# A change to a kernel

A Trainium2 kernel in raw Bass. Each change is traced through the code before it is run; then its result is given, and at the end why.

## The inputs

From the reference program:

~~~python
kernel_name = 'mk_vit_tower_d1_tok_img768_r4_e442e7'
~~~

The reference program's inputs, by name, type and shape:

~~~text
x: float32 [64, 3, 224, 224]
L0_tok_W: float32 [192, 768]
L0_tok_b: float32 [192]
L0_attn_qkv_w: float32 [576, 192]
L0_attn_qkv_b: float32 [576]
L0_attn_ln_g: float32 [192]
L0_attn_ln_b: float32 [192]
L0_ffn_W1: float32 [8, 768, 192]
L0_ffn_b1: float32 [8, 768]
L0_ffn_W2: float32 [8, 192, 768]
L0_ffn_b2: float32 [8, 192]
L0_ffn_Wr1: float32 [192, 192]
L0_ffn_br1: float32 [192]
L0_ffn_Wr2: float32 [8, 192]
L0_ffn_br2: float32 [8]
~~~

## The kernel

This version passes the check below. Parts that the changes do not touch are left out, as marked.

~~~python
from contextlib import ExitStack
import concourse.bass as bass
from concourse import mybir
F32 = mybir.dt.float32
F16 = mybir.dt.float16
BF16 = mybir.dt.bfloat16
U32 = mybir.dt.uint32
ALU = mybir.AluOpType
ACT = mybir.ActivationFunctionType
AX = mybir.AxisListType
P = 128
IMAGES = 64
TOKENS = 196
DIM = 192
HI = DIM - P
PATCH_DIM = 768
PCH = PATCH_DIM // P
HEADS = 12
HEAD_DIM = 16
HG = 4
GROUPS = HEADS // HG
ROWS = 2 * HEAD_DIM
HALF = TOKENS // 2
PAIR = 2
PAIRS = IMAGES // PAIR
COLS = PAIR * TOKENS
TILES = PAIR * 2
STEPS = GROUPS * PAIR
ALL_STEPS = PAIRS * STEPS
BETA = 0.2
EPS = 1e-5
SCALE = HEAD_DIM ** -0.5
PW = TOKENS + 2
# ... lines 34 to 39 stand in the diff
UNITS = FCH // 2
GT = 256
GTILES = GT // P
FGROUPS = IMAGES * TOKENS // GT
EU = EXPERTS * UNITS
LAG = 2
MID = 4
def wait(eng, sem, value):
    if not isinstance(value, int) or value > 0:
        eng.wait_ge(sem, value)
class Step:
    def __init__(self, body, kk, ahead):
        k = kk + ahead
        self.s = body * BODY_STEPS + k
        self.pair = body * BODY_PAIRS + k // STEPS
        self.there = not isinstance(body, int) or 0 <= self.s < ALL_STEPS
        self.q = (k // STEPS) % 2
        self.odd = k % 2
        self.group = k % GROUPS
        self.image = (k // GROUPS) % PAIR
        self.first = k % STEPS == 0
        self.before = body + (k // STEPS) // 2
class Pair:
    def __init__(self, body, kk, ahead):
        k = kk // STEPS + ahead
        self.u = body * BODY_PAIRS + k
        self.there = not isinstance(body, int) or 0 <= self.u < PAIRS
        self.q = k % 2
        self.before = body + k // 2
def run_bodies(eng, step):
    step(0, -1)
    for kk in range(BODY_STEPS):
        step(0, kk)
# ... lines 73 to 79 stand in the diff
    ctx = ExitStack()
    with ctx:
        def sb(name, shape, dt=F32):
            return ctx.enter_context(nc.sbuf_tensor(name, shape, dt))
        def ps(name, shape, dt=F32):
# ... lines 85 to 87 left out
        wtok = sb("wtok", [P, PCH, DIM])
        wqk_a = sb("wqk_a", [P, 2 * GROUPS, P])
        wqk_b = sb("wqk_b", [HI, 2 * GROUPS, P])
        wv_a = sb("wv_a", [P, DIM])
        wv_b = sb("wv_b", [HI, DIM])
        btok = sb("btok", [HALF, DIM])
        bqk = sb("bqk", [P, 2 * GROUPS])
        bq_scaled = sb("bq_scaled", [P, GROUPS])
        bv = sb("bv", [HALF, DIM])
        lnc = sb("lnc", [P, 4])
        rowc = sb("rowc", [P, 2 + HG])
        ident = sb("ident", [P, P])
        ident16 = sb("ident16", [P, P], BF16)
        max_sel = sb("max_sel", [P, HG, HALF], BF16)
        minus_half = sb("minus_half", [HALF, TILES])
        one_eps = sb("one_eps", [HALF, TILES])
        eps_sq = sb("eps_sq", [HALF, TILES])
        spacer = sb("spacer", [HALF, 1])
        x_buf = [sb(f"x_buf{i}", [P, PCH, COLS]) for i in range(2)]
# ... lines 107 to 111 left out
        xn = sb("xn", [HALF, TILES, DIM])
        xt_a = sb("xt_a", [P, COLS])
        xt_b = sb("xt_b", [HI, COLS])
        padded = sb("padded", [P, 2 * GROUPS * PAIR, PW])
# ... lines 116 to 133 left out
        p_bank = [ps(f"p_bank{i}", [P, 512]) for i in range(2)]
# ... lines 135 to 138 left out
        x_in = [sem(f"x_in{i}") for i in range(2)]
        p_ready = [sem(f"p_ready{i}") for i in range(2)]
# ... lines 141 to 146 left out
        xn_ready = sem("xn_ready")
        xt_a_ready = sem("xt_a_ready")
        xt_b_ready = sem("xt_b_ready")
        v_ready = sem("v_ready")
        padded_ready = sem("padded_ready")
        beside_ready = sem("beside_ready")
        qk_ready = sem("qk_ready")
# ... lines 154 to 162 left out
        max_rows_ready = sem("max_rows_ready")
        t_ready = sem("t_ready")
        probs_ready = sem("probs_ready")
        o_ready = sem("o_ready")
# ... lines 167 to 174 left out
        USES = 6
# ... lines 176 to 178 left out
        def _(sp):
            for dst, src in LOADS:
                sp.dma_start(dst[:], src).then_inc(weights_in, 16)
            def load_x(pr):
                if pr.there:
                    wait(sp, p_ready[1], USES * (pr.u - 2) + 1)
                    sp.dma_start(x_buf[pr.q][:], x_t[bass.ds(pr.u, 1)].rearrange("o p c n -> (o p) c n")
                                 ).then_inc(x_in[pr.q], 16)
            def stack(pr, which):
                if pr.there:
                    sp.wait_ge(lo_ready, 2 * pr.u + which + 1)
                    dst = (q_stack, k_stack)[which][pr.q]
                    tiles = slice(which * GROUPS * PAIR, (which + 1) * GROUPS * PAIR)
                    order = ((qk_hi, qk_lo, qk_hi, qk_lo), (qk_hi, qk_hi, qk_lo, qk_lo))[which]
                    for r, part in enumerate(order):
                        for hh in range(HG):
                            sp.dma_start(dst[32 * r:32 * r + 32, hh::HG, :],
                                         part[32 * hh:32 * hh + 32, tiles, :].rearrange("p (g i) n -> p g (i n)",
                                                                                      i=PAIR)
                                         ).then_inc((q_stacked, k_stacked)[which], 16)
            def rows(dram, pr):
                return dram[bass.ds(pr.u, 1)].rearrange("o c p e -> p (o c) e")
            def store_h(pr):
                if pr.there:
                    sp.wait_ge(h_ready, 2 * pr.u + 2)
                    sp.dma_start(rows(h_dram, pr), h_buf[:]).then_inc(h_stored, 16)
            def store_att(pr):
                if pr.there:
                    sp.wait_ge(att_ready, (pr.u + 1) * STEPS)
                    sp.dma_start(rows(att_dram, pr), att[pr.q][:]).then_inc(att_stored[pr.q], 16)
            def step(body, kk):
                k = kk % STEPS
                if kk == -1:
                    load_x(Pair(0, 0, 0))
                    load_x(Pair(0, 0, 1))
                    store_h(Pair(0, 0, 0))
# ... lines 215 to 228 stand in the diff
            for i in range(2):
                sp.wait_ge(att_stored[i], 16 * PAIRS // 2)
        @block.tensor
# ... lines 232 to 285 stand in the diff
                    pe.wait_ge(max_rows_ready, min(st.s + 3, ALL_STEPS) if isinstance(st.s, int) else st.s + 3)
                    wait(pe, att_ready, st.s)
                    for u in range(2):
                        last = nc.tensor.transpose(m_bank[0:HALF, u * P:(u + 1) * P],
                                                   mixed[st.odd][:, u * HALF:(u + 1) * HALF], ident[:])
                    last.then_inc(back_ready, 1)
# ... lines 292 to 303 stand in the diff
                            last = nc.tensor.matmul(s_bank[hh % 2][0:HALF, u, 0:TOKENS],
# ... lines 305 to 314 stand in the diff
                            out = t_bank[hh % 2][0:HALF, v, 0:TOKENS]
                            nc.tensor.matmul(out, k_stack[st.q][:, head, head_cols(st, v)],
                                             q_stack[st.q][:, head, head_cols(st)], start=True, stop=False)
                            last = nc.tensor.matmul(out, max_sel[:, hh, :],
                                                    max_rows[st.odd][:].rearrange("p u n -> p (u n)"),
                                                    start=False, stop=True)
                        last.then_inc(t_ready, 1)
            def mix(st):
                if st.there:
                    pe.wait_ge(probs_ready, HG * (st.s + 1))
                    if st.first:
                        pe.wait_ge(v_ready, PAIR * (st.pair + 1))
                    wait(pe, mixed_ready, st.s)
                    for v in range(2):
                        for hh in range(HG):
                            last = nc.tensor.matmul(o_bank[32 * hh:32 * hh + 32, 0:TOKENS],
                                                    v_buf[st.q][:, 2 * st.image + v, HG * st.group + hh, :],
                                                    probs[st.odd][:, hh, v, :], start=(v == 0), stop=(v == 1))
                    last.then_inc(o_ready, 1)
            def transpose_max(st):
                if st.there:
                    pe.wait_ge(max_parts_ready, st.s + 1)
                    wait(pe, att_ready, st.s - 2)
                    for u in range(2):
# ... lines 339 to 369 stand in the diff
            for i in range(2):
                nc.vector.memset(v_buf[i][:], 0.0).then_inc(consts_set, 1)
                nc.vector.memset(max_parts[i][:], 0.0).then_inc(consts_set, 1)
            nc.vector.memset(padded[:], 0.0).then_inc(consts_set, 1)
# ... lines 374 to 379 left out
            dve.wait_ge(weights_in, 16 * len(LOADS))
            for hh in range(HG):
                nc.vector.tensor_copy(max_sel[:, hh, :], rowc[:, 2 + hh:3 + hh].to_broadcast([P, HALF])
                                      ).then_inc(consts_set, 1)
# ... lines 384 to 395 stand in the diff
                    nc.vector.tensor_copy(parts[:, :, :, 0], row_max[st.odd][:]).then_inc(max_hi_ready, 1)
                    dve.wait_ge(max_hi_ready, st.s + 1)
                    nc.vector.tensor_tensor(parts[:, :, :, 1], row_max[st.odd][:], parts[:, :, :, 0], ALU.subtract
                                            ).then_inc(max_parts_ready, 1)
            def normalise(st):
                if st.there:
                    dve.wait_ge(back_ready, st.s + 1)
                    wait(dve, att_ready, st.s)
                    if st.first:
                        wait(dve, att_stored[st.q], 16 * st.before)
                    nc.vector.reciprocal(recip[:], back_tr[:, :, :, HEAD_DIM:HEAD_DIM + 1]).then_inc(recip_ready, 1)
                    dve.wait_ge(recip_ready, st.s + 1)
                    width = HG * HEAD_DIM
                    out = att[st.q][:, 2 * st.image:2 * st.image + 2, st.group * width:(st.group + 1) * width]
                    nc.vector.tensor_tensor(out.rearrange("p u (h d) -> p u h d", h=HG),
                                            back_tr[:, :, :, 0:HEAD_DIM],
                                            recip[:].to_broadcast([HALF, 2, HG, HEAD_DIM]), ALU.mult
                                            ).then_inc(att_ready, 1)
            def take_h(pr, half):
                if pr.there:
                    dve.wait_ge(p_ready[half], USES * pr.u + 1)
                    if half == 0:
                        wait(dve, h_stored, 16 * pr.u)
                        wait(dve, xn_ready, pr.u)
                    h2 = h_buf[:, 2 * half:2 * half + 2, :]
                    nc.vector.tensor_tensor(h2, p_bank[half][0:HALF, 0:2 * DIM].rearrange("p (c e) -> p c e", c=2),
                                            btok[:].unsqueeze(1).to_broadcast([HALF, 2, DIM]), ALU.add
                                            ).then_inc(h_ready, 1)
                    dve.wait_ge(h_ready, 2 * pr.u + half + 1)
                    for c in (2 * half, 2 * half + 1):
                        nc.vector.bn_stats(stats[:, c, :], h_buf[:, c, :]).then_inc(stats_ready, 1)
                    if half == 1:
                        dve.wait_ge(stats_ready, TILES * (pr.u + 1))
                        wait(dve, rstd_ready, pr.u)
                        nc.vector.memset(spacer[:], 0.0)
                        for c in range(TILES):
                            nc.vector.bn_aggr(meanvar[:, c, :], stats[:, c, :]).then_inc(meanvar_ready, 1)
            def layernorm(pr):
                if pr.there:
                    dve.wait_ge(rstd_ready, pr.u + 1)
                    wait(dve, xt_b_ready, pr.u)
                    for c in range(TILES):
                        ins = nc.vector.tensor_scalar(xn[:, c, :], h_buf[:, c, :], meanvar[:, c, 0:1], rstd[:, c:c + 1],
                                                      ALU.subtract, ALU.mult)
                    ins.then_inc(xn_ready, 1)
            def take_xt_a(pr):
                if pr.there:
                    dve.wait_ge(p_ready[0], USES * pr.u + 2)
                    nc.vector.tensor_scalar(xt_a[:], p_bank[0][:, 0:COLS], lnc[:, 0:1], lnc[:, 1:2], ALU.mult, ALU.add
                                            ).then_inc(xt_a_ready, 1)
            def take_v(pr):
# ... lines 447 to 453 stand in the diff
                            bv[:].rearrange("p (h d) -> p h d", h=HEADS).unsqueeze(1)
                            .to_broadcast([HALF, 2, HEADS, HEAD_DIM]), ALU.add).then_inc(v_ready, 1)
            def add_tilde(pr, which):
                if pr.there:
                    tiles = slice(which * GROUPS * PAIR, (which + 1) * GROUPS * PAIR)
                    dve.wait_ge(beside_ready, 2 * pr.u + which + 1)
                    wait(dve, lo_ready, 2 * pr.u + which - 1)
# ... lines 461 to 500 stand in the diff
            def copy_mixed(st):
                if st.there:
                    act.wait_ge(o_ready, st.s + 1)
                    wait(act, back_ready, st.s - 1)
                    nc.scalar.copy(mixed[st.odd][:], o_bank[:, 0:TOKENS]).then_inc(mixed_ready, 1)
            def copy_max_rows(st):
                if st.there:
                    act.wait_ge(max_tr_ready, st.s + 1)
                    wait(act, t_ready, HG * (st.s - 1))
                    nc.scalar.copy(max_rows[st.odd][:], max_tr[:, :, 0:HALF]).then_inc(max_rows_ready, 1)
            def take_xt_b(pr):
                if pr.there:
# ... lines 513 to 557 stand in the diff
            pool.wait_ge(consts_set, CONSTS)
            def inverse_deviation(pr):
                if pr.there:
                    pool.wait_ge(meanvar_ready, TILES * (pr.u + 1))
# ... lines 562 to 567 left out
                    wait(pool, xn_ready, pr.u)
                    nc.gpsimd.tensor_tensor(rstd[:], var_eps[1][:], minus_half[:], ALU.pow).then_inc(rstd_ready, 1)
            def add_beside(pr, which):
                if pr.there:
                    tiles = slice(which * GROUPS * PAIR, (which + 1) * GROUPS * PAIR)
                    pool.wait_ge(padded_ready, 2 * GROUPS * pr.u + GROUPS * (which + 1))
                    wait(pool, qk_ready, 2 * pr.u + which - 1)
                    nc.gpsimd.tensor_tensor(beside[:, tiles, :], padded[:, tiles, 0:TOKENS], padded[:, tiles, 2:PW],
                                            ALU.add).then_inc(beside_ready, 1)
# ... lines 577 to 582 stand in the diff
                                            ).then_inc(lo_ready, 1)
            def step(body, kk):
                k = kk % STEPS
                if kk == -1:
                    first = Pair(0, 0, 0)
                    inverse_deviation(first)
                    add_beside(first, 0)
                    add_beside(first, 1)
# ... lines 591 to 602 stand in the diff
                 ident_in, b1_parts, out):
    ctx = ExitStack()
    with ctx:
        def sb(name, shape, dt=F32):
# ... lines 607 to 614 left out
        w1l_b = sb("w1l_b", [HI + 3, EXPERTS, HIDDEN], BF16)
        w2h = sb("w2h", [P, EXPERTS, FCH, DIM], BF16)
        w2l = sb("w2l", [P, EXPERTS, FCH, DIM], BF16)
        stage_a = [sb(f"stage_a{i}", [P, HIDDEN]) for i in range(2)]
        stage_b = [sb(f"stage_b{i}", [P, HIDDEN]) for i in range(2)]
        stage_2 = [sb(f"stage_2{i}", [P, FCH, DIM]) for i in range(2)]
# ... lines 621 to 623 left out
        r1_a = sb("r1_a", [P, DIM])
        r1_b = sb("r1_b", [HI, DIM])
# ... lines 626 to 631 left out
        ident = sb("ident2", [P, P])
# ... lines 633 to 642 left out
        xn = sb("xn2", [P, GTILES, 2, P])
# ... lines 644 to 683 left out
        xn_ready = sem("xn_ready2")
# ... lines 685 to 705 left out
        YU = 1 + EXPERTS
# ... lines 707 to 721 left out
        def _(sp):
            sp.dma_start(b1_rows[:], b1).then_inc(b1_in, 16)
            for dst, src in SMALL:
                sp.dma_start(dst[:], src).then_inc(small_in, 16)
# ... lines 726 to 743 left out
            sp.dma_start(w1l_b[HI:HI + 3].rearrange("r e f -> r (e f)"), b1_parts).then_inc(bias_in, 16)
# ... lines 745 to 758 left out
        def _(pe):
            pe.wait_ge(small_in, 16 * len(SMALL))
            pe.wait_ge(bias_in, 16)
            def transpose_x(body, q):
                g = 2 * body + q
                if in_range(g):
                    pe.wait_ge(xn_ready, g + 1)
                    wait(pe, routed, ROUTE_OPS * (g - 1) + 1)
                    for b in range(2):
                        for j in range(GTILES):
                            last = nc.tensor.transpose(x_bank[:, b, j * P:(j + 1) * P], xn[:, j, b, :], ident[:])
                    last.then_inc(xt_ps_ready, 1)
            def router_hidden(body, q):
                g = 2 * body + q
                if in_range(g):
                    pe.wait_ge(xt_ready, g + 1)
                    wait(pe, gate_t_ready, g)
                    for b, (f0, nf) in enumerate(((0, P), (P, HI))):
                        nc.tensor.matmul(r_bank[0:nf, b, :], r1_a[:, f0:f0 + nf], xt[:, 0, :], start=True, stop=False)
                        last = nc.tensor.matmul(r_bank[0:nf, b, :], r1_b[:, f0:f0 + nf], xt[0:HI, 1, :], start=False,
                                                stop=True)
                    last.then_inc(r1_ready, 1)
            def router_scores(body, q):
                g = 2 * body + q
                if in_range(g):
                    pe.wait_ge(rh_ready, 2 * (g + 1))
                    pe.wait_ge(xh_ready, 3 * (g + 1))
                    for j in range(GTILES):
# ... lines 787 to 789 left out
                        last = nc.tensor.matmul(x_bank[:, 0, j * 8:(j + 1) * 8], rh[0:HI, 1, cols], r2_b[:],
                                                start=False, stop=True)
                    last.then_inc(score_ps_ready, 1)
            def transpose_gates(body, q):
                g = 2 * body + q
                if in_range(g):
                    pe.wait_ge(gate_ready, g + 1)
                    for j in range(GTILES):
                        last = nc.tensor.transpose(r_bank[0:EXPERTS, 0, j * P:(j + 1) * P], gate[q][:, j, :], ident[:])
                    last.then_inc(gate_ps_ready, 1)
            def gated_bias(g, q):
                pe.wait_ge(gate_t_ready, g + 1)
                use, bank = YU * g, y_bank[q * YU % 2]
                wait(pe, ye_taken, use - 1)
                for j in range(GTILES):
                    last = nc.tensor.matmul(bank[:, j, 0:DIM], gate_t[:, j * P:(j + 1) * P], b2_sb[:], start=True,
                                            stop=True)
                last.then_inc(ye_ready, 1)
            def hidden(g, q, n):
# ... lines 809 to 816 left out
                for c in range(2):
# ... lines 818 to 823 left out
                    last = nc.tensor.matmul(o, w1l_b[:, e, f], xe[q][:], start=False, stop=True)
                last.then_inc(mid_ready, 1)
            def project(g, q, n):
                e, c0 = n // UNITS, 2 * (n % UNITS)
                use, bank = YU * g + 1 + e, y_bank[(q * YU + 1 + e) % 2]
# ... lines 829 to 831 left out
                for j in range(GTILES):
                    cols = slice(j * P, (j + 1) * P)
                    for c in range(2):
                        first = n % UNITS == 0 and c == 0 and j == 0
# ... lines 836 to 841 left out
                        last = nc.tensor.matmul(o, ml[n % MID][:, c, cols], w2h[:, e, c0 + c, :], start=False,
                                                stop=end, skip_group_check=True)
                last.then_inc(mixed_in, 1)
# ... lines 845 to 871 left out
        def _(dve):
            def b1_split_op(ins, n):
                ins.then_inc(b1_parts_ready, 1)
# ... lines 875 to 881 left out
            for i in range(2):
                nc.vector.memset(xe[i][HI:HI + 3, :], 1.0).then_inc(consts_set, 1)
# ... lines 884 to 903 left out
            def layernorm(body, q):
                g = 2 * body + q
                if in_range(g):
                    dve.wait_ge(rstd_ready, g + 1)
                    wait(dve, xt_ps_ready, g)
                    for j in range(GTILES):
                        for b, f0, c0, nf in ((0, 0, 0, P), (1, P, 0, HI), (1, P, HI, HI)):
                            last = nc.vector.tensor_scalar(xn[:, j, b, c0:c0 + nf], y_buf[q][:, j, f0:f0 + nf],
                                                           meanvar[:, j, 0:1], rstd[:, j:j + 1],
                                                           ALU.subtract, ALU.mult)
                    last.then_inc(xn_ready, 1)
            def split_x(body, q):
                g = 2 * body + q
                if in_range(g):
# ... lines 918 to 922 left out
                    nc.vector.tensor_tensor(low, xt[HI:P, 1, :], low, ALU.subtract).then_inc(xl_ready, 1)
# ... lines 924 to 968 left out
            def take_expert(g, q, e):
                dve.wait_ge(ye_ready, YU * g + 2 + e)
                dve.wait_ge(ye_taken, YU * g + 1 + e)
                for j in range(GTILES):
                    last = nc.vector.scalar_tensor_tensor(acc[q][:, j, :], y_bank[(q * YU + 1 + e) % 2][:, j, 0:DIM],
                                                          gate[q][:, j, e:e + 1], acc[q][:, j, :], ALU.mult, ALU.add)
                last.then_inc(ye_taken, 1)
            def take_low(g, n):
                dve.wait_ge(mh_ready, EU * g + n + 1)
                wait(dve, mixed_in, EU * g + n - MID + 1)
                nc.vector.scalar_tensor_tensor(ml[n % MID][:], mid_bank[n % MID][:], 0.0, mh[n % MID][:],
                                               ALU.max, ALU.subtract).then_inc(ml_ready, 1)
# ... lines 981 to 1010 left out
        def _(act):
# ... lines 1012 to 1018 left out
            def take_xt(body, q):
                g = 2 * body + q
                if in_range(g):
# ... lines 1022 to 1028 left out
                    nc.scalar.copy(xe[q][0:HI, :], x_bank[0:HI, 1, :]).then_inc(xh_ready, 1)
# ... lines 1030 to 1037 left out
            def exponentials(body, q):
                g = 2 * body + q
                if in_range(g):
                    act.wait_ge(routed, ROUTE_OPS * g + 5)
                    nc.scalar.activation(expd[:], less_top[:], ACT.Exp).then_inc(expd_ready, 1)
# ... lines 1043 to 1048 left out
            def take_high(g, n):
                act.wait_ge(mid_ready, EU * g + n + 1)
                wait(act, mixed_in, EU * g + n - MID + 1)
                nc.scalar.activation(mh[n % MID][:], mid_bank[n % MID][:], ACT.Relu).then_inc(mh_ready, 1)
# ... lines 1053 to 1075 left out
        def _(pool):
# ... lines 1077 to 1083 left out
            def inverse_deviation(body, q):
                g = 2 * body + q
                if in_range(g):
# ... lines 1087 to 1089 left out
                    wait(pool, xn_ready, g)
# ... lines 1091 to 1107 left out
def layout(x, L0_tok_W, L0_tok_b, L0_attn_qkv_w, L0_attn_qkv_b, L0_attn_ln_g, L0_attn_ln_b, L0_ffn_W1, L0_ffn_b1,
# ... lines 1109 to 1123 left out
    for hh in range(HG):
# ... lines 1125 to 1129 left out
    return {
# ... lines 1131 to 1140 left out
        "br1": np.stack([br1[:P], np.tile(br1[P:], 2)], axis=1),
# ... lines 1142 to 1160 left out
~~~

## The check

Each version is built for the chip and then run in the instruction-level simulator with its race detector on. The run must end, and the outputs must be finite and agree with the reference within bounds. A version can fail by a data race, a semaphore race, a deadlock, NaN or inf, wrong values, a read of memory that it has not written, or a refusal by the build. The simulator fills memory that was never written with NaN and refuses most reads of bytes that still belong to an earlier tile.

## Change 1, to the kernel above

~~~diff
--- before.py
+++ after.py
@@ -34,6 +34,7 @@
 BODY_PAIRS = 2
 BODY_STEPS = BODY_PAIRS * STEPS
 BODIES = PAIRS // BODY_PAIRS
+DRAIN = 3
 EXPERTS = 8
 HIDDEN = 768
 FCH = HIDDEN // P
@@ -73,7 +74,7 @@
     with eng.Fori(1, BODIES - 1) as body:
         for kk in range(BODY_STEPS):
             step(body, kk)
-    for kk in range(BODY_STEPS + 2):
+    for kk in range(BODY_STEPS + DRAIN):
         step(BODIES - 1, kk)
 def attention_phase(nc, x_t, w_tok, w_qk_a, w_qk_b, w_v_a, w_v_b, b_tok, b_qk, b_v, ln_cols, row_consts, ident_in,
                     h_dram, att_dram):
@@ -215,14 +216,14 @@
                     stack(Pair(0, 0, 0), 0)
                     stack(Pair(0, 0, 0), 1)
                     store_h(Pair(0, 0, 1))
+                elif k == 0:
+                    load_x(Pair(body, kk, 2))
                 elif k == 1:
-                    load_x(Pair(body, kk, 2))
+                    stack(Pair(body, kk, 1), 0)
+                    stack(Pair(body, kk, 1), 1)
+                elif k == 2:
                     store_att(Pair(body, kk, -1))
-                elif k == 2:
-                    stack(Pair(body, kk, 1), 0)
-                elif k == 3:
-                    stack(Pair(body, kk, 1), 1)
-                elif k == 5:
+                elif k == 4:
                     store_h(Pair(body, kk, 2))
             run_bodies(sp, step)
             sp.wait_ge(h_stored, 16 * PAIRS)
@@ -232,54 +233,52 @@
         def _(pe):
             pe.wait_ge(weights_in, 16 * len(LOADS))
             pe.wait_ge(consts_set, CONSTS)
-            def project_patches(pr, half):
-                if pr.there:
-                    if half == 0:
-                        pe.wait_ge(x_in[pr.q], 16 * (pr.before + 1))
-                    wait(pe, padded_ready, USES * (pr.u - 1) + 5 + half)
-                    for c in range(2):
-                        t0 = (2 * half + c) * HALF
-                        for f in range(PCH):
-                            last = nc.tensor.matmul(p_bank[half][0:HALF, c * DIM:(c + 1) * DIM],
-                                                    x_buf[pr.q][:, f, t0:t0 + HALF], wtok[:, f, :],
-                                                    start=(f == 0), stop=(f == PCH - 1))
-                    last.then_inc(p_ready[half], 1)
+            def project_patches(pr, half, c):
+                if pr.there:
+                    if c == 0:
+                        if half == 0:
+                            pe.wait_ge(x_in[pr.q], 16 * (pr.before + 1))
+                        wait(pe, v_ready, PAIR * (pr.u - 1) + half + 1)
+                    t0 = (2 * half + c) * HALF
+                    for f in range(PCH):
+                        ins = nc.tensor.matmul(p_bank[half][0:HALF, c * DIM:(c + 1) * DIM],
+                                               x_buf[pr.q][:, f, t0:t0 + HALF], wtok[:, f, :],
+                                               start=(f == 0), stop=(f == PCH - 1))
+                    if c == 1:
+                        ins.then_inc(p_ready[half], 1)
             def claim(pr, n):
                 if 2 <= n < 4:
                     pe.wait_ge((xt_a_ready, xt_b_ready)[n - 2], pr.u + 1)
-                elif 4 <= n < 6:
-                    pe.wait_ge(v_ready, PAIR * pr.u + n - 3)
-                elif n >= 6:
-                    pe.wait_ge(padded_ready, USES * pr.u + n - 5)
+                elif n >= 4:
+                    pe.wait_ge(padded_ready, 2 * GROUPS * pr.u + n - 3)
                 return p_bank[n % 2], p_ready[n % 2]
-            def transpose_xn(pr):
-                if pr.there:
-                    pe.wait_ge(xn_ready, pr.u + 1)
-                    for n, (f0, nf) in enumerate(((0, P), (P, HI))):
-                        bank, ready = claim(pr, n)
-                        for c in range(TILES):
-                            last = nc.tensor.transpose(bank[0:nf, c * HALF:(c + 1) * HALF], xn[:, c, f0:f0 + nf],
-                                                       ident[0:HALF, 0:HALF])
-                        last.then_inc(ready, 1)
-            def project_v(pr):
-                if pr.there:
-                    pe.wait_ge(xt_a_ready, pr.u + 1)
-                    pe.wait_ge(xt_b_ready, pr.u + 1)
-                    for im in range(PAIR):
-                        bank, ready = claim(pr, 2 + im)
-                        for c in range(2):
-                            t0 = (2 * im + c) * HALF
-                            out = bank[0:HALF, c * DIM:(c + 1) * DIM]
-                            nc.tensor.matmul(out, xt_a[:, t0:t0 + HALF], wv_a[:], start=True, stop=False)
-                            last = nc.tensor.matmul(out, xt_b[:, t0:t0 + HALF], wv_b[:], start=False, stop=True)
-                        last.then_inc(ready, 1)
-            def project_qk(pr, which):
-                if pr.there:
-                    for i in range(which * GROUPS, (which + 1) * GROUPS):
-                        bank, ready = claim(pr, 4 + i)
-                        nc.tensor.matmul(bank[:, 0:COLS], wqk_a[:, i, :], xt_a[:], start=True, stop=False)
-                        nc.tensor.matmul(bank[:, 0:COLS], wqk_b[:, i, :], xt_b[:], start=False, stop=True
-                                         ).then_inc(ready, 1)
+            def transpose_xn(pr, n):
+                if pr.there:
+                    if n == 0:
+                        pe.wait_ge(xn_ready, pr.u + 1)
+                    f0, nf = ((0, P), (P, HI))[n]
+                    bank, ready = claim(pr, n)
+                    for c in range(TILES):
+                        last = nc.tensor.transpose(bank[0:nf, c * HALF:(c + 1) * HALF], xn[:, c, f0:f0 + nf],
+                                                   ident[0:HALF, 0:HALF])
+                    last.then_inc(ready, 1)
+            def project_qk(pr, i):
+                if pr.there:
+                    if i == 0:
+                        pe.wait_ge(xt_b_ready, pr.u + 1)
+                    bank, ready = claim(pr, 2 + i)
+                    nc.tensor.matmul(bank[:, 0:COLS], wqk_a[:, i, :], xt_a[:], start=True, stop=False)
+                    nc.tensor.matmul(bank[:, 0:COLS], wqk_b[:, i, :], xt_b[:], start=False, stop=True
+                                     ).then_inc(ready, 1)
+            def project_v(pr, im):
+                if pr.there:
+                    bank, ready = claim(pr, 2 + 2 * GROUPS + im)
+                    for c in range(2):
+                        t0 = (2 * im + c) * HALF
+                        out = bank[0:HALF, c * DIM:(c + 1) * DIM]
+                        nc.tensor.matmul(out, xt_a[:, t0:t0 + HALF], wv_a[:], start=True, stop=False)
+                        last = nc.tensor.matmul(out, xt_b[:, t0:t0 + HALF], wv_b[:], start=False, stop=True)
+                    last.then_inc(ready, 1)
             def transpose_back(st):
                 if st.there:
                     pe.wait_ge(mixed_ready, st.s + 1)
@@ -292,12 +291,12 @@
             def head_cols(st, u=None):
                 t0 = st.image * TOKENS + (0 if u is None else u * HALF)
                 return slice(t0, t0 + (TOKENS if u is None else HALF))
-            def scores(st):
+            def scores(st, heads):
                 if st.there:
-                    if st.first:
+                    if st.first and heads[0] == 0:
                         pe.wait_ge(q_stacked, (st.pair + 1) * STACKED)
                         pe.wait_ge(k_stacked, (st.pair + 1) * STACKED)
-                    for hh in range(HG):
+                    for hh in heads:
                         head = HG * st.group + hh
                         wait(pe, max_ready, HG * st.s + hh - 1)
                         for u in range(2):
@@ -305,10 +304,11 @@
                                                     q_stack[st.q][:, head, head_cols(st, u)],
                                                     k_stack[st.q][:, head, head_cols(st)], start=True, stop=True)
                         last.then_inc(s_ready, 1)
-            def scores_less_max(st):
+            def scores_less_max(st, heads):
                 if st.there:
-                    pe.wait_ge(max_rows_ready, st.s + 1)
-                    for hh in range(HG):
+                    if heads[0] == 0:
+                        pe.wait_ge(max_rows_ready, st.s + 1)
+                    for hh in heads:
                         head = HG * st.group + hh
                         wait(pe, probs_ready, HG * st.s + hh - 1)
                         for v in range(2):
@@ -339,31 +339,62 @@
                         last = nc.tensor.transpose(max_tr[:, u, 0:HALF], max_parts[st.odd][:, u, :],
                                                    ident16[0:HALF, 0:HALF])
                     last.then_inc(max_tr_ready, 1)
+            def before_max(body, kk):
+                k = kk % STEPS
+                if k == 0:
+                    project_qk(Pair(body, kk, 1), 3)
+                    project_qk(Pair(body, kk, 1), 4)
+                elif k == 1:
+                    project_v(Pair(body, kk, 1), 0)
+                elif k == 2:
+                    project_patches(Pair(body, kk, 2), 0, 1)
+                elif k == 3:
+                    project_patches(Pair(body, kk, 2), 1, 1)
+                elif k == 4:
+                    transpose_xn(Pair(body, kk, 2), 0)
+                elif k == 5:
+                    project_qk(Pair(body, kk, 2), 0)
+            def after_max(body, kk):
+                k = kk % STEPS
+                if k == 0:
+                    project_qk(Pair(body, kk, 1), 5)
+                elif k == 1:
+                    project_v(Pair(body, kk, 1), 1)
+                    project_patches(Pair(body, kk, 2), 0, 0)
+                elif k == 2:
+                    project_patches(Pair(body, kk, 2), 1, 0)
+                elif k == 4:
+                    transpose_xn(Pair(body, kk, 2), 1)
+                elif k == 5:
+                    project_qk(Pair(body, kk, 2), 1)
+                    project_qk(Pair(body, kk, 2), 2)
+            def fill_pipeline():
+                for u in range(2):
+                    pr = Pair(0, 0, u)
+                    for half in range(2):
+                        for c in range(2):
+                            project_patches(pr, half, c)
+                    transpose_xn(pr, 0)
+                    transpose_xn(pr, 1)
+                    for i in range((2 - u) * GROUPS):
+                        project_qk(pr, i)
+                    if u == 0:
+                        project_v(pr, 0)
+                        project_v(pr, 1)
             def step(body, kk):
-                k = kk % STEPS
+                if kk == -1:
+                    fill_pipeline()
                 transpose_back(Step(body, kk, -2))
-                if kk == -1:
-                    first = Pair(0, 0, 0)
-                    project_patches(first, 0)
-                    project_patches(first, 1)
-                    transpose_xn(first)
-                    project_v(first)
-                    project_qk(first, 0)
-                    project_qk(first, 1)
-                    project_patches(Pair(0, 0, 1), 0)
-                    project_patches(Pair(0, 0, 1), 1)
-                scores(Step(body, kk, 1))
-                scores_less_max(Step(body, kk, 0))
+                scores(Step(body, kk, 1), (0, 1))
+                scores_less_max(Step(body, kk, 0), (0, 1))
                 mix(Step(body, kk, -1))
+                scores(Step(body, kk, 1), (2, 3))
+                scores_less_max(Step(body, kk, 0), (2, 3))
                 if kk >= 0:
-                    if k == 0:
-                        transpose_xn(Pair(body, kk, 1))
-                        project_v(Pair(body, kk, 1))
-                    elif k in (1, 2):
-                        project_qk(Pair(body, kk, 1), k - 1)
-                    elif k in (4, 5):
-                        project_patches(Pair(body, kk, 2), k - 4)
+                    before_max(body, kk)
                 transpose_max(Step(body, kk, 1))
+                if kk >= 0:
+                    after_max(body, kk)
             run_bodies(pe, step)
         @block.vector
         def _(dve):
@@ -384,12 +415,14 @@
             nc.vector.tensor_scalar(bq_scaled[:], bqk[:, 0:GROUPS], rowc[:, 0:1], None, ALU.mult
                                     ).then_inc(consts_set, 1)
             nc.vector.tensor_copy(ident16[:], ident[:]).then_inc(consts_set, 1)
-            def row_maxima(st):
+            def row_maxima(st, heads):
                 if st.there:
-                    for hh in range(HG):
+                    for hh in heads:
                         dve.wait_ge(s_ready, HG * st.s + hh + 1)
                         nc.vector.reduce_max(row_max[st.odd][:, :, hh:hh + 1], s_bank[hh % 2][0:HALF, :, 0:TOKENS],
                                              AX.X).then_inc(max_ready, 1)
+            def split_maxima(st):
+                if st.there:
                     dve.wait_ge(max_ready, HG * (st.s + 1))
                     wait(dve, max_tr_ready, st.s - 1)
                     parts = max_parts[st.odd][:].rearrange("p u (h r) -> p u h r", h=HG)
@@ -447,7 +480,7 @@
                 if pr.there:
                     wait(dve, o_ready, STEPS * (pr.u - 1))
                     for im in range(PAIR):
-                        dve.wait_ge(p_ready[im], USES * pr.u + 3)
+                        dve.wait_ge(p_ready[im], USES * pr.u + USES)
                         out = v_buf[pr.q][:, 2 * im:2 * im + 2, :, 0:HEAD_DIM]
                         nc.vector.tensor_tensor(
                             out, p_bank[im][0:HALF, 0:2 * DIM].rearrange("p (c h d) -> p c h d", c=2, h=HEADS),
@@ -461,40 +494,47 @@
                     nc.vector.scalar_tensor_tensor(qk[:, tiles, :], beside[:, tiles, :], rowc[:, 1:2],
                                                    padded[:, tiles, 1:TOKENS + 1], ALU.mult, ALU.add
                                                    ).then_inc(qk_ready, 1)
+            def fill_pipeline():
+                for u in range(2):
+                    pr = Pair(0, 0, u)
+                    take_h(pr, 0)
+                    take_h(pr, 1)
+                    layernorm(pr)
+                    take_xt_a(pr)
+                    if u == 0:
+                        add_tilde(pr, 0)
+                        add_tilde(pr, 1)
+                        take_v(pr)
             def step(body, kk):
                 k = kk % STEPS
                 if kk == -1:
-                    first, second = Pair(0, 0, 0), Pair(0, 0, 1)
-                    take_h(first, 0)
-                    take_h(first, 1)
-                    layernorm(first)
-                    take_xt_a(first)
-                    take_v(first)
-                    add_tilde(first, 0)
-                    add_tilde(first, 1)
-                    take_h(second, 0)
-                    take_h(second, 1)
-                row_maxima(Step(body, kk, 1))
-                if kk >= 0 and k == 0:
-                    layernorm(Pair(body, kk, 1))
+                    fill_pipeline()
+                row_maxima(Step(body, kk, 1), (0, 1))
                 normalise(Step(body, kk, -2))
+                if kk >= 0 and k == 4:
+                    layernorm(Pair(body, kk, 2))
+                row_maxima(Step(body, kk, 1), (2, 3))
+                split_maxima(Step(body, kk, 1))
                 if kk >= 0:
                     if k == 0:
-                        take_xt_a(Pair(body, kk, 1))
+                        add_tilde(Pair(body, kk, 1), 0)
+                    elif k == 1:
                         take_v(Pair(body, kk, 1))
+                        add_tilde(Pair(body, kk, 1), 1)
                     elif k in (2, 3):
-                        add_tilde(Pair(body, kk, 1), k - 2)
-                    elif k in (4, 5):
-                        take_h(Pair(body, kk, 2), k - 4)
+                        take_h(Pair(body, kk, 2), k - 2)
+                    elif k == 4:
+                        take_xt_a(Pair(body, kk, 2))
             run_bodies(dve, step)
         @block.scalar
         def _(act):
             act.wait_ge(weights_in, 16 * len(LOADS))
             act.wait_ge(consts_set, CONSTS)
-            def exponentials(st):
+            def exponentials(st, heads):
                 if st.there:
-                    wait(act, o_ready, st.s - 1)
-                    for hh in range(HG):
+                    if heads[0] == 0:
+                        wait(act, o_ready, st.s - 1)
+                    for hh in heads:
                         act.wait_ge(t_ready, HG * st.s + hh + 1)
                         nc.scalar.activation(probs[st.odd][:, hh], t_bank[hh % 2][0:HALF, :, 0:TOKENS], ACT.Exp
                                              ).then_inc(probs_ready, 1)
@@ -513,45 +553,60 @@
                     act.wait_ge(p_ready[1], USES * pr.u + 2)
                     nc.scalar.activation(xt_b[:], p_bank[1][0:HI, 0:COLS], ACT.Identity, bias=lnc[0:HI, 3:4],
                                          scale=lnc[0:HI, 2:3]).then_inc(xt_b_ready, 1)
-            def take_qk(pr, which):
-                if pr.there:
-                    wait(act, qk_ready, 2 * pr.u + which - 1)
-                    for i in range(which * GROUPS, (which + 1) * GROUPS):
-                        n = 4 + i
-                        act.wait_ge(p_ready[n % 2], USES * pr.u + 2 + n // 2)
-                        out = padded[:, PAIR * i:PAIR * (i + 1), 1:TOKENS + 1]
-                        src = p_bank[n % 2][:, 0:COLS].rearrange("p (i n) -> p i n", i=PAIR)
-                        if which == 0:
-                            ins = nc.scalar.activation(out, src, ACT.Identity, bias=bq_scaled[:, i:i + 1],
-                                                       scale=rowc[:, 0:1])
-                        else:
-                            ins = nc.scalar.activation(out, src, ACT.Identity, bias=bqk[:, i:i + 1])
-                        ins.then_inc(padded_ready, 1)
+            def take_qk(pr, i):
+                if pr.there:
+                    which, n = i // GROUPS, 2 + i
+                    if i % GROUPS == 0:
+                        wait(act, qk_ready, 2 * pr.u + which - 1)
+                    act.wait_ge(p_ready[n % 2], USES * pr.u + 2 + n // 2)
+                    out = padded[:, PAIR * i:PAIR * (i + 1), 1:TOKENS + 1]
+                    src = p_bank[n % 2][:, 0:COLS].rearrange("p (i n) -> p i n", i=PAIR)
+                    if which == 0:
+                        ins = nc.scalar.activation(out, src, ACT.Identity, bias=bq_scaled[:, i:i + 1],
+                                                   scale=rowc[:, 0:1])
+                    else:
+                        ins = nc.scalar.activation(out, src, ACT.Identity, bias=bqk[:, i:i + 1])
+                    ins.then_inc(padded_ready, 1)
             def take_high(pr, which):
                 if pr.there:
                     tiles = slice(which * GROUPS * PAIR, (which + 1) * GROUPS * PAIR)
                     act.wait_ge(qk_ready, 2 * pr.u + which + 1)
                     wait(act, (q_stacked, k_stacked)[which], STACKED * pr.u)
                     nc.scalar.copy(qk_hi[:, tiles, :], qk[:, tiles, :]).then_inc(hi_ready, 1)
+            def fill_pipeline():
+                for u in range(2):
+                    pr = Pair(0, 0, u)
+                    take_xt_b(pr)
+                    for i in range((2 - u) * GROUPS):
+                        take_qk(pr, i)
+                    if u == 0:
+                        take_high(pr, 0)
+                        take_high(pr, 1)
             def step(body, kk):
                 k = kk % STEPS
                 if kk == -1:
-                    first = Pair(0, 0, 0)
-                    take_xt_b(first)
-                    take_qk(first, 0)
-                    take_qk(first, 1)
-                    take_high(first, 0)
-                    take_high(first, 1)
-                exponentials(Step(body, kk, 0))
+                    fill_pipeline()
+                exponentials(Step(body, kk, 0), (0, 1))
                 copy_mixed(Step(body, kk, -1))
+                exponentials(Step(body, kk, 0), (2, 3))
                 if kk >= 0:
                     if k == 0:
-                        take_xt_b(Pair(body, kk, 1))
-                    elif k in (1, 2):
-                        take_qk(Pair(body, kk, 1), k - 1)
+                        take_qk(Pair(body, kk, 1), 3)
+                        take_qk(Pair(body, kk, 1), 4)
+                    elif k == 2:
+                        take_high(Pair(body, kk, 1), 1)
+                    elif k == 5:
+                        take_qk(Pair(body, kk, 2), 0)
                 copy_max_rows(Step(body, kk, 1))
-                if kk >= 0 and k in (2, 3):
-                    take_high(Pair(body, kk, 1), k - 2)
+                if kk >= 0:
+                    if k == 0:
+                        take_qk(Pair(body, kk, 1), 5)
+                        take_high(Pair(body, kk, 1), 0)
+                    elif k == 4:
+                        take_xt_b(Pair(body, kk, 2))
+                    elif k == 5:
+                        take_qk(Pair(body, kk, 2), 1)
+                        take_qk(Pair(body, kk, 2), 2)
             run_bodies(act, step)
         @block.gpsimd
         def _(pool):
@@ -577,6 +632,7 @@
             def take_low(pr, which):
                 if pr.there:
                     tiles = slice(which * GROUPS * PAIR, (which + 1) * GROUPS * PAIR)
+                    wait(pool, t_ready, HG * STEPS * (pr.u - 1))
                     pool.wait_ge(hi_ready, 2 * pr.u + which + 1)
                     wait(pool, (q_stacked, k_stacked)[which], STACKED * pr.u)
                     nc.gpsimd.tensor_tensor(qk_lo[:, tiles, :], qk[:, tiles, :], qk_hi[:, tiles, :], ALU.subtract
@@ -591,12 +647,13 @@
                     take_low(first, 0)
                     take_low(first, 1)
                     inverse_deviation(Pair(0, 0, 1))
-                elif k in (1, 2):
-                    add_beside(Pair(body, kk, 1), k - 1)
+                elif k == 0:
+                    add_beside(Pair(body, kk, 1), 0)
+                    take_low(Pair(body, kk, 1), 0)
+                elif k == 1:
+                    add_beside(Pair(body, kk, 1), 1)
+                    take_low(Pair(body, kk, 1), 1)
                 elif k == 3:
-                    take_low(Pair(body, kk, 1), 0)
-                    take_low(Pair(body, kk, 1), 1)
-                elif k == 5:
                     inverse_deviation(Pair(body, kk, 2))
             run_bodies(pool, step)
 def expert_phase(nc, h_dram, att_dram, w1_a, w1_b, w2, b1, wr1_a, wr1_b, br1, wr2_a, wr2_b, br2, b2, expert_ids,
~~~

### Trace

1. The hunks in order.
 - Constants and `run_bodies`: `DRAIN = 3`, so the last body runs kk 0..14.
 - Sync queue: load at k=0, both stacks at k=1, `store_att` at k=2, `store_h` at k=4.
 - Tensor: patches are split by c and wait on `v_ready`; `claim`, `project_qk` and `project_v` are renumbered so QK comes before V in `p_bank`; scores are split by heads; `before_max`, `after_max` and `fill_pipeline` are added.
 - Vector: `row_maxima` is split from `split_maxima`; `take_v` waits for `USES * pr.u + USES`; there is a new fill and schedule.
 - Scalar: `exponentials` is split; `take_qk` goes per tile; there is a new fill and schedule.
 - Pool: `take_low` gains a `t_ready` wait and the schedule moves.

2. `p_bank` numbering. Per pair and bank the uses are patches 1, transpose 2, QK i=0..5 as n=2..7, and V as n=8,9.
 - `take_qk` waits `USES * pr.u + 2 + n // 2`: i=0 gives 3, i=1 gives 3, i=5 (n=7) gives 5. V is the sixth increment, which matches `USES * pr.u + USES`.
 - `claim`: n=2,3 wait on `xt_a_ready`/`xt_b_ready`, the readers of the transposes. n=4 waits padded 6u+1 (QK 0 taken), n=7 waits 6u+4 (QK 3), n=8 waits 6u+5 (QK 4), n=9 waits 6u+6 (QK 5). Each is the previous user of that bank.
 - Next pair's patches wait `PAIR * (pr.u - 1) + half + 1`: half 0 needs V image 0 taken, half 1 needs image 1.
 - Transposes rely on `xn_ready`, which follows both `take_h` reads.
 No bank is overwritten while being read.

3. Does splitting c=0 and c=1 of a patch group damage it? The second group's start clears bits in the whole bank, as the Trainium skill states for PSUM, but the c=0 group has already ended with `stop=(f == PCH - 1)`. Its data stay, and nothing adds to it afterwards. The other matmuls between them use other banks, and the increment comes only at c=1. Closed.

4. Are `xt_a` and `xt_b` overwritten too early? Pair u's `take_xt_a` waits `p_ready[0]` 6u+2, set by pair u's transpose. On the tensor queue pair u-1's V (k=1) precedes pair u's transposes (k=4), and the skill states matmuls complete in program order. In the fill, pair 0's V also precedes pair 1's transposes. `project_qk` i=0 waits on both xt semaphores (one in `claim`), and later tiles and V follow it. Closed.

5. Fill, for deadlock.
 - Tensor: patches(0), transposes, QK 0..5, V, then pair 1 patches, transposes, QK 0..2.
 - Pair 1's patches need `v_ready` 1 and 2. Vector reaches `take_v` after both `add_tilde`, which need `beside_ready` 1 and 2. Pool gets those from padded 3 and 6, from scalar, from QK 0..5. All are issued before V.
 - Vector's `take_h(1,0)` needs `h_stored` 16: sync issues `store_h(0)` ahead of the stacks.
 - `layernorm(1)` needs `rstd_ready` 2. Pool first finishes `take_low` 0 and 1, needing `hi_ready` 2; scalar does `take_high` before `take_xt_b(1)`. For u=0 the `t_ready` wait is -24, which `wait` skips.
 - QK 2 of pair 1 needs padded 7, from scalar's tile 0.
 The fill ends.

6. Head order in a middle step t. Tensor issues scores(t+1;0,1), less_max(t;0,1), mix(t-1), scores(2,3), less_max(2,3).
 - Scores hh=2 needs `max_ready` 4(t+1)+1, from vector's first maximum.
 - less_max hh=2 needs `probs_ready` 4t+1, from scalar's first exponential.
 - mix(t-1) needs `probs_ready` 4t and `mixed_ready` t-1, both from the previous trip.
 - `copy_mixed` between the exponential halves needs o_ready t, issued before less_max(2,3).
 `transpose_max` needs `split_maxima`, which follows all four maxima. No circle.

7. Tensor and scalar over one pair, with pair numbers relative to the current one.
 - k=0: QK 3 and 4 need padded 6u+2 and 6u+3, from the prior k=5. Scalar takes 3 and 4 before `copy_max_rows`. QK 5 needs 6u+4, already available. Scalar then takes 5 and waits `qk_ready` 2u+1; vector's `add_tilde` 0 depends on pool's beside 0, needing padded 6u+3.
 - k=1: V0 precedes `transpose_max`, V1 follows; vector takes V after `split_maxima`. Patches(+2,0,0) wait on that `take_v`. Vector needs nothing later from tensor.
 - k=2 and 3: patches finish before `transpose_max`, and `take_h` follows.
 - k=4: `layernorm` gets rstd from pool k=3, fed by `take_h` at k=3; transpose 0 waits on it, after scores(2,3), which vector's next maxima need.
 - k=5: QK 0, then QK 1 and 2 after the max; scalar's tile 0 precedes its copy.
 All closed.

8. Sync and pool. Pool k=1 `take_low(+1,1)` waits for `hi_ready` 2u+2, given by scalar at k=2. Does k=2 wait on pool or sync? Tensor k=2 uses x loaded at sync k=0, ahead of the blocked stack. Vector k=2 needs `att_stored` for pair u-2's slot, stored one pair earlier, and `h_stored` from the previous k=4. `add_beside(1)` precedes `take_low(1)`. Scores of the next pair start at k=5. No deadlock.

9. Stack buffers. Stacking pair u now starts at k=1 of pair u-1, into the slot of pair u-2. Could scores of u-2 still read it? `take_low` waits `HG * STEPS * (pr.u - 1)` on `t_ready`: every less-max through pair u-2 is done, and their plain scores precede them on tensor. `stack` waits `lo_ready`, so both stacks are ordered. `q_stacked` cannot mix pairs, since the next low part waits `STACKED * pr.u`.

10. Conversion buffers. `padded` which=0 is rewritten after `qk_ready` 2u-1, which=1 after 2u: `add_tilde`, itself after pool's read. `qk` is rewritten after `lo_ready` of the same half, which follows the high copy. `v_buf` is rewritten after `o_ready` 6(u-1), the last mix of pair u-2. `row_max` is reused two steps later; `s_ready` for that step follows a `transpose_max` that waited `max_parts_ready`.

11. m bank. `transpose_max(t+1)` waits `att_ready` t-1, so vector's read of `back_tr` is done; `transpose_back(t-2)` waits `max_rows_ready` t+1, so scalar's read is done. Unchanged waits still fit the order.

12. Tail and bounds. At body 15: kk=13 normalises step 191; kk=14 has k=2, `store_att(Pair(15,14,-1))` is pair 31, waiting 192. With two drain steps it would be missing; three cover it. Pair +1 at kk=12 is 33, not there. In the loop the largest is body 14, kk=11, +2: pair 31. kk=-1 gives k=5, but every engine tests kk first. Initial `load_x` 0 and 1 and k=0 loads cover all pairs; `p_ready[1]` 6(u-2)+1 is still the patch use.

13. Forecast. No new tensor or operand kind was added, so there is no new space or legality question in the printed lines. The riskiest access is the earlier stacking into `q_stack`/`k_stack`, closed by `wait(pool, t_ready, HG * STEPS * (pr.u - 1))`; the second is the renumbered bank claims, closed by `padded_ready` with n - 3. The version is expected to pass.

Verdict before the run: it passes the check (chance of passing: 88 in 100).

### Result

The version passed the check.

## Why change 1 passed

A near version deadlocked:

~~~text
DeadlockException: Deadlock detected!
simulate(): machine quiescent with 5 timeline(s) still parked — deadlock:
  The program has branches, so an instruction said to be still to come may never run.
  Core 0: SP is stuck at I-5022 (UnconditionalBranch, just after kernel.py:208): att_stored1 (Sem137) is 240 and must be >= 256. Everything found on this core that adds to it has run; SP I-361 (DMACopy, kernel.py:208) is the last in program order.
[cut]
~~~

From that version to this one:

~~~diff
--- before.py
+++ after.py
@@ -35,4 +35,5 @@
 BODY_STEPS = BODY_PAIRS * STEPS
 BODIES = PAIRS // BODY_PAIRS
+DRAIN = 3
 EXPERTS = 8
 HIDDEN = 768
@@ -74,5 +75,5 @@
         for kk in range(BODY_STEPS):
             step(body, kk)
-    for kk in range(BODY_STEPS + 2):
+    for kk in range(BODY_STEPS + DRAIN):
         step(BODIES - 1, kk)
 def attention_phase(nc, x_t, w_tok, w_qk_a, w_qk_b, w_v_a, w_v_b, b_tok, b_qk, b_v, ln_cols, row_consts, ident_in,
~~~

The pass could most easily have broken at the last attention store. The change moves `store_att(Pair(body, kk, -1))` from `k == 1` to `k == 2`. The last body is `BODIES - 1` = 15. Pair 31 is reached there only when kk // 6 is 2, which with `k == 2` means kk = 14: `Pair(15, 14, -1)` gives 30 + 1 = 31. `range(BODY_STEPS + DRAIN)` ends at kk = 14, so that store is issued. It waits on `att_ready` 192, which `normalise` of step 191 supplies at kk = 13.

The near version kept `range(BODY_STEPS + 2)`, which ends at kk = 13, so pair 31 was never stored. Slot 1 takes the 16 odd pairs. Fifteen stores give 240, while the closing `sp.wait_ge(att_stored[i], 16 * PAIRS // 2)` asks for 256. The message says exactly that: `att_stored1` "is 240 and must be >= 256", and everything found on the core that adds to it has run. In the kernel before the change the store stood at `k == 1`, so kk = 13 reached it with two drain steps.

The rule comes from the code and the message: the drain must reach the k of every late action on the last pair.

On a chip. No chip run of this version is shown, and a pass in the simulator leaves that open.

The trace in hindsight. The forecast was right. Step 12 decided it: "With two drain steps it would be missing; three cover it" is what the near version's 240 against 256 shows. Step 7 has one false phrase: "QK 5 needs 6u+4, already available". That count comes from `take_qk(Pair(body, kk, 1), 3)` in the same k = 0, so the wait can still block when tensor reaches it. It closes because scalar's tile 3 waits for QK 3, which tensor issues ahead of QK 5, and scalar takes it before tile 5. Step 11 depends partly on left-out lines for the layout of `m_bank`. The pass settles the deadlock doubts of steps 5 to 8 in the simulator. Step 13 names the stacking as the riskiest access, while the near fault lay in the drain count.

To carry over. When a change moves a stage to a later step of an unrolled software pipeline, recount whether the drain trips after the last body still reach that stage for the last item, and compare the total with the closing semaphore wait.
